# A change to a kernel

A Trainium2 kernel in raw Bass. Each change is traced through the code before it is run; then its result is given, and at the end why.

## The inputs

From the reference program:

~~~python
kernel_name = 'mk_gnn_preln_d2_gnn_r8_b230d1'
~~~

The reference program's inputs, by name, type and shape:

~~~text
x: float32 [6250, 256]
src: int32 [100000]
dst: int32 [100000]
edge_type_64: int32 [100000]
L0_gnn_w_in: float32 [256, 256]
L0_gnn_b_in: float32 [256]
L0_gnn_ln1_g: float32 [2, 256]
L0_gnn_ln1_b: float32 [2, 256]
L0_gnn_ln2_g: float32 [2, 256]
L0_gnn_ln2_b: float32 [2, 256]
L0_gnn_wq: float32 [2, 256, 256]
L0_gnn_bq: float32 [2, 256]
L0_gnn_wk: float32 [2, 256, 256]
L0_gnn_bk: float32 [2, 256]
L0_gnn_wv: float32 [2, 256, 256]
L0_gnn_bv: float32 [2, 256]
L0_gnn_wo: float32 [2, 256, 256]
L0_gnn_bo: float32 [2, 256]
L0_gnn_w1: float32 [2, 256, 1024]
L0_gnn_b1: float32 [2, 1024]
L0_gnn_w2: float32 [2, 1024, 256]
L0_gnn_b2: float32 [2, 256]
L1_gnn_query_emb: float32 [256]
L1_gnn_Wq: float32 [256, 256]
L1_gnn_bq: float32 [256]
L1_gnn_Wk: float32 [256, 256]
L1_gnn_bk: float32 [256]
L1_gnn_Wv: float32 [256, 256]
L1_gnn_bv: float32 [256]
L1_gnn_rel_w: float32 [64, 64]
L1_gnn_Wo: float32 [256, 256]
L1_gnn_bo: float32 [256]
L1_gnn_gamma: float32 [256]
L1_gnn_beta: float32 [256]
~~~

## The kernel

This version passes the check below. Parts that the changes do not touch are left out, as marked.

~~~python
from contextlib import ExitStack, nullcontext
import numpy as np
import concourse.bass as bass
from concourse import mybir
F32 = mybir.dt.float32
I32 = mybir.dt.int32
BF16 = mybir.dt.bfloat16
ALU = mybir.AluOpType
ACT = mybir.ActivationFunctionType
AX_X = mybir.AxisListType.X
P = 128
N = 6250
E = 100000
D = 256
F = 1024
NB = -(-N // P)
NPAD = NB * P
KD = D // P
KF = F // P
EP = -(-E // P)
EPAD = EP * P
CH = 4
CPS = 6
W = CH * CPS
KMAX = NB + E // W
HB = 17
NHB = EP // HB // 2
TYPES = 64
CLASSES = 64
SKIP = 8191
BIG = 3e38
EPS = 1e-5
# ... lines 33 to 38 stand in the diff
RING = 4
SETTLED = []
DEPTH = 3
SCATTER_LAG = 5
STORE_LAG = 5
def settle(eng):
    eng.sem_inc(SETTLED[0], 1)
class Steps:
    def __init__(self, eng, sem, base=0):
        self.eng, self.sem, self.base, self.n = eng, sem, base, 0
    def __call__(self, ins):
        self.n += 1
        ins.then_inc(self.sem, 1)
        self.eng.wait_ge(self.sem, self.base + self.n)
class Passed:
    def __init__(self, eng, semaphore, by=1):
        self.eng, self.semaphore, self.by = eng, semaphore, by
        self.count = eng.alloc_register()
        eng.reg_mov(self.count, 0)
    def wait(self):
        self.eng.reg_add(self.count, self.count, self.by)
        self.eng.wait_ge(self.semaphore, self.eng.snap(self.count, min_val=1))
def pick(eng, which, do, choices=(0, 1)):
    if isinstance(which, int):
# ... lines 63 to 68 left out
    with eng.If(which < choices[half]):
        pick(eng, which, do, choices[:half])
        eng.nop()
    with eng.Else():
        pick(eng, which, do, choices[half:])
        eng.nop()
def build(nc, x, src, dst, edge_type_64, w, out):
    with ExitStack() as ctx:
# ... lines 77 to 90 left out
        kv_dram = [dram(f"kv_dram{l}", [N, 2 * D]) for l in range(3)]
        rec_dram = [dram("rec_dram0", [NB, P, REC])] + [dram(f"rec_dram{l}", [NB, P, 4 * D]) for l in (1, 2)]
        kv = sb("kv", [P, 2 * W, 2 * D])
        arena = kv[:].rearrange("p a b -> p (a b)")
        used = [0]
        def carve(n, dt=F32, shape=None):
            words = n if dt != BF16 else -(-n // 2)
            view = arena[:, used[0]:used[0] + words].bitcast(dt)[:, 0:n]
            used[0] += words
            assert used[0] <= 2 * W * 2 * D
            return view
        ident = sb("ident", [P, P])
# ... lines 103 to 114 left out
        onehot = shared[:, 0:CPS * CH * TYPES // 2].bitcast(BF16).rearrange("p (c n) -> p c n", c=CPS)
        onehotT = shared[:, CPS * CH * TYPES // 2:CPS * CH * TYPES // 2 + P].bitcast(BF16).rearrange(
# ... lines 117 to 133 left out
        rec_out = sb("rec_out", [P, OUT_RING, REC])
        scatter_to = sb("scatter_to", [P, RING], I32)
        idx = sb("idx", [P, 2, W], I32)
        meta = sb("meta", [P, META_RING, 2 * W])
# ... lines 138 to 143 left out
        prod = sb("prod", [P, D])
# ... lines 145 to 167 left out
        ps_acc = pb("ps_acc", [P, 512])
        ps_big = pb("ps_big", [P, 2, 512])
        ps_rel = ps_big[:, :, 0:CH * TYPES]
# ... lines 171 to 181 left out
        EW = EP + W
# ... lines 183 to 196 left out
        before = carve(CLASSES * NB)
# ... lines 198 to 235 left out
        def bias_load(at, row):
            return bias_rest[:, at:at + D], row.rearrange("(a n) -> a n", a=1).broadcast_to([3, D])
# ... lines 238 to 266 left out
        with nc.Block() as block:
            @block.sync
            def _(sp):
# ... lines 270 to 276 left out
                with sp.Fori(0, NHB) as i:
# ... lines 278 to 303 left out
            def _(act):
                act.wait_ge(t_ld_edges, 32)
                settle(act)
                with act.Fori(0, NHB) as i:
                    for u in range(2):
                        with act.If(i >= 1):
                            act.wait_ge(t_winst[u], 16 * i)
                            settle(act)
                        for n in range(2):
                            at = edge_i[:, bass.ds(n * EW + (i * 2 + u) * HB, 1)]
                            at = bass.AP(tensor=at.tensor, offset=at.offset, ap=[at.ap[0], [1, HB], [1, W]])
                            ins = nc.scalar.copy(window_sb[u][:, :, n * W:(n + 1) * W], at)
                        ins.then_inc(t_win, 1)
            @block.tensor
            def _(pe):
# ... lines 319 to 321 left out
                with pe.Fori(0, NHB) as i:
                    for u in range(2):
                        pe.wait_ge(t_oh, i * 2 + u + 2)
                        for t in range(HB):
                            mm = nc.tensor.matmul(ps_w[:, 0:NB], oh_lo[u][:, t, :], oh_hi[u][:, t, :], start=False,
                                                  stop=False, skip_group_check=True)
                        mm.then_inc(t_hist, 1)
# ... lines 329 to 340 left out
                nc.tensor.transpose(ps_t[0:NB, 0, :], deg_rank, ident[:]).then_inc(t_degT, 1)
            @block.vector
            def _(dve):
# ... lines 344 to 357 left out
                nc.vector.tensor_scalar(ident[:], iota_f[:], part_f[:], None, ALU.is_equal)
# ... lines 359 to 368 left out
                counted = Passed(dve, t_hist)
                with dve.Fori(0, NHB) as i:
                    for u in range(2):
                        with dve.If(i >= 1):
                            counted.wait()
                            settle(dve)
                        at = bass.ds((i * 2 + u) * HB, HB)
                        nc.vector.tensor_tensor(
                            oh_lo[u], iota_b.unsqueeze(1).broadcast_to([P, HB, P]),
                            lo_b[:, at].unsqueeze(2).broadcast_to([P, HB, P]), ALU.is_equal)
                        nc.vector.tensor_tensor(
                            oh_hi[u], iota_b[:, 0:NB].unsqueeze(1).broadcast_to([P, HB, NB]),
                            hi_b[:, at].unsqueeze(2).broadcast_to([P, HB, NB]), ALU.is_equal).then_inc(t_oh, 1)
# ... lines 382 to 434 left out
                ceil_div(b0[:, 2:3], b0[:, 0:1], CH)
                ceil_div(b0[:, 3:4], b0[:, 2:3], CPS)
                step(nc.vector.tensor_scalar(b0[:, 4:5], b0[:, 3:4], -1.0, -float(CPS), ALU.add, ALU.mult))
# ... lines 438 to 446 left out
        class Blocks:
            def __init__(self, eng):
                self.eng = eng
                self.chunks = eng.alloc_register()
                self.rounds = eng.alloc_register()
                eng.reg_mov(self.chunks, 0)
                eng.reg_mov(self.rounds, 0)
            def next(self, b):
                def word(c, lo, hi):
                    sl = slice(2 * b + c, 2 * b + c + 1) if isinstance(b, int) else bass.ds(2 * b + c, 1)
                    return self.eng.value_load(block_row[0:1, sl], min_val=lo, max_val=hi)
                last, earlier = word(0, 1, CPS), word(1, 0, KMAX)
                before = [self.eng.snap(reg, min_val=0, max_val=most)
                          for reg, most in ((self.chunks, KMAX * CPS), (self.rounds, KMAX))]
                self.eng.reg_add(self.chunks, self.chunks, earlier * CPS + last)
                self.eng.reg_add(self.rounds, self.rounds, earlier + 1)
                return last, before[0], earlier, before[1]
        def round_number(k):
            return nc.s_assert_within(k, 0, KMAX - 1, skip_runtime_bounds_check_because="a block has a round per W edges of its fullest node at most")
        def behind(b, lag):
            return nc.s_assert_within(b - lag, 0, NB - 1 - lag, skip_runtime_bounds_check_because="runs only where b is at least the lag")
        def one(parity):
            return slice(parity, parity + 1) if isinstance(parity, int) else bass.ds(parity, 1)
# ... lines 470 to 482 left out
        def transposes(to, of, done):
            for c in range(KD):
                mm = nc.tensor.transpose(to[:, c, :], of[:, c * P:(c + 1) * P], ident[:])
            mm.then_inc(done, 1)
        def bias(to, at):
            nc.tensor.matmul(to, ones_rows[:], bias_parts[:, at:at + to.shape[-1]], start=True, stop=False)
        def project(to, ofT, wt, at, cols=(0, D)):
            a, z = cols
            bias(to, at + a)
            for c in range(KD):
                mm = nc.tensor.matmul(to, ofT[:, c, :], wt[:, c, a:z], start=False, stop=(c == KD - 1))
            return mm
# ... lines 495 to 516 left out
        def exists(b):
            return not isinstance(b, int) or 0 <= b < NB
        with nc.Block() as block:
            @block.sync
            def _(sp):
                blocks = Blocks(sp)
                with sp.Fori(0, NB) as b:
                    _, _, earlier, before_b = blocks.next(b)
                    with sp.Fori(0, earlier + 1) as j:
                        k = round_number(before_b + j)
                        sp.wait_ge(p_slot, k + 1)
                        sp.dma_start(slot_index[bass.ds(k, 1)].rearrange("a p w -> p (a w)"),
                                     flat(idx[:, one(k % 2), :])).then_inc(p_slotst, 16)
                        sp.dma_start(slot_meta[bass.ds(k, 1)].rearrange("a p w -> p (a w)"),
                                     flat(meta[:, one(k % 2), :])).then_inc(p_slotst, 16)
# ... lines 532 to 534 left out
            def _(pool):
                def gather_x(b):
                    def do(u):
                        pool.indirect_dma_start(
                            rec_in[:, u, AT_X:AT_X + D], None, x,
                            bass.IndirectOffsetOnAxis(ap=scatter_to[:, u:u + 1], axis=0),
                            bounds_check=N - 1, oob_is_err=False).then_inc(p_x[u % 2], 16)
# ... lines 542 to 544 left out
                def scatter_kv(b):
                    def do(u):
                        pool.indirect_dma_start(
                            kv_dram[0], bass.IndirectOffsetOnAxis(ap=scatter_to[:, u:u + 1], axis=0),
                            rec_in[:, u, AT_K:AT_K + 2 * D], None, bounds_check=N - 1,
                            oob_is_err=False).then_inc(p_kvst[u % 2], 16)
# ... lines 551 to 553 left out
                def gather_windows(k):
                    def do(u):
                        pool.indirect_dma_start(
                            window[:, u, :], None, windows, bass.IndirectOffsetOnAxis(ap=window_at[:, u:u + 1], axis=0),
                            bounds_check=EPAD - 1, oob_is_err=False).then_inc(p_win, 16)
# ... lines 559 to 561 left out
                def iteration(b):
# ... lines 563 to 567 left out
                    with pool.Fori(0, earlier + 1) as j:
                        gather_windows(before_b + j + 1)
                    pool.nop()
# ... lines 571 to 573 left out
                iteration(0)
                iteration(1)
                with pool.Fori(2, NB - 1) as b:
                    iteration(b)
                iteration(NB - 1)
# ... lines 579 to 583 left out
                pool.wait_ge(p_win, pool.snap(blocks.rounds, min_val=1) * 16 + 16)
                settle(pool)
            @block.vector
            def _(dve):
                def number_nodes(b):
                    if not isinstance(b, int) or b >= RING:
# ... lines 590 to 615 left out
                def slots(b, earlier, before_b):
                    with dve.Fori(0, earlier + 1) as j:
# ... lines 618 to 621 left out
                        with dve.If(j < earlier):
# ... lines 623 to 625 left out
                        with dve.Else():
# ... lines 627 to 629 left out
                        with dve.If(k >= 2):
                            stored.wait()
                            settle(dve)
                        m = flat(meta[:, one(k % 2), :])
# ... lines 634 to 640 left out
                        nc.vector.tensor_scalar(flat(idx[:, one(k % 2), :]), index_f[:], float(SKIP), None,
# ... lines 642 to 644 left out
                    dve.nop()
                def iteration(b):
# ... lines 647 to 659 left out
                    if exists(b):
                        slots(b, earlier, before_b)
                        if not isinstance(b, int) or b < 2 * W:
                            nc.vector.tensor_copy(kv[:, one(b), :].rearrange("p a (z d) -> p (a z) d", d=D),
                                                  zeros_b[:].unsqueeze(1).broadcast_to([P, 2, D]))
                stored = Passed(dve, p_slotst, 32)
# ... lines 666 to 669 left out
                for b in range(RING - 1):
                    iteration(b)
                with dve.Fori(RING - 1, NB - 1) as b:
                    iteration(b)
                iteration(NB - 1)
                iteration(NB)
            @block.scalar
            def _(act):
                def record(b):
# ... lines 679 to 682 left out
                    if not isinstance(b, int) or b:
# ... lines 684 to 686 left out
                def iteration(b):
# ... lines 688 to 711 left out
                iteration(0)
                iteration(1)
                with act.Fori(2, NB) as b:
                    iteration(b)
                iteration(NB)
# ... lines 717 to 719 left out
            def _(pe):
                def iteration(b):
# ... lines 722 to 725 left out
                        pe.wait_ge(p_xnb, b)
                        transposes(ps_t2, xnb, p_tb)
                    if exists(b):
                        pe.wait_ge(p_taT, b + 1)
                        project(ps_w[:, 0:D], xnaT, w_in, B_IN).then_inc(p_h, 1)
                    if exists(b - 1):
                        pe.wait_ge(p_tbT, b)
                        if not isinstance(b, int) or b >= 2:
                            pe.wait_ge(p_rec, b - 1)
                            settle(pe)
                        project_qkv(0, xnbT, p_qkv)
                iteration(0)
                iteration(1)
# ... lines 739 to 749 stand in the diff
            H = HEADS[l]
            DH = D // H
            scale = 1.0 / float(np.sqrt(DH))
            typed = l == 2
            by_rec = 32 if l == 1 else 16
            kept = AT_K if l == 0 else AT_V
            s = dict(between, **{name: sem(f"l{l}_{name}") for name in moved_by_dma})
            if l:
                with nc.Block() as block:
# ... lines 759 to 765 stand in the diff
            chunks = kv[:].rearrange("p (r s) d -> p r s d", s=CH)
            def last_round(counts):
                last, chunks_before, earlier, rounds_before = counts
                return (round_number(rounds_before + earlier), chunks_before + earlier * CPS, last)
            def iterate(eng, iteration, peeled=DEPTH):
                for b in range(peeled):
                    iteration(b)
                with eng.Fori(peeled, NB) as b:
                    iteration(b)
                for b in range(NB, NB + DEPTH):
                    iteration(b)
            def earlier_rounds(eng, counts, do):
                _, chunks_before, earlier, rounds_before = counts
                with eng.If(earlier > 0):
                    with eng.Fori(0, earlier) as j:
                        do(round_number(rounds_before + j), chunks_before + j * CPS, CPS)
                    eng.nop()
            with nc.Block() as block:
                @block.sync
                def _(sp):
# ... lines 786 to 796 stand in the diff
                            settle(sp)
                        sp.dma_start(flat(idx[:, one(k % 2), :]),
                                     slot_index[bass.ds(k, 1)].rearrange("a p w -> p (a w)")).then_inc(s["idx"], 16)
                        with sp.If(k >= META_RING):
                            scored.wait()
                            settle(sp)
                        with sp.If(k >= 1):
                            sp.wait_ge(s["meta"], 16 * k)
                            settle(sp)
                        sp.dma_start(flat(meta[:, one(k % META_RING), :]),
                                     slot_meta[bass.ds(k, 1)].rearrange("a p w -> p (a w)")).then_inc(s["meta"], 16)
                    def load_record(b):
                        def load(a, z, of):
                            sp.dma_start(flat(rec_in[:, one(b % RING), a:z]), of).then_inc(s["rec"], 16)
                        with sp.If(b >= RING):
                            released.wait()
                            settle(sp)
                        with sp.If(b >= 1):
                            sp.wait_ge(s["rec"], by_rec * b)
# ... lines 816 to 825 left out
                    with sp.Fori(0, NB) as b:
# ... lines 827 to 829 left out
                        with sp.If(earlier > 0):
                            with sp.Fori(0, earlier) as j:
                                load_slots(round_number(rounds_before + j + 1))
                            sp.nop()
                @block.gpsimd
                def _(pool):
                    summed, recorded = Passed(pool, s["summed"]), Passed(pool, s["recq"])
                    scattered, stored = Passed(pool, s["scat"], 16), Passed(pool, s["recst"], 16)
                    def scatter(b):
                        def do(u):
                            if typed:
# ... lines 841 to 843 left out
                            pool.indirect_dma_start(
                                to, bass.IndirectOffsetOnAxis(ap=scatter_to[:, u:u + 1], axis=0), of, None,
                                bounds_check=N - 1, oob_is_err=False).then_inc(s["scat"], 16)
                        recorded.wait()
                        settle(pool)
                        with pool.If(b >= 1) if not isinstance(b, int) else nullcontext():
                            scattered.wait()
                            settle(pool)
                        pick(pool, b % OUT_RING, do, range(OUT_RING))
                        if typed:
                            return
                        with pool.If(b >= 1) if not isinstance(b, int) else nullcontext():
                            stored.wait()
                            settle(pool)
                        pool.dma_start(rec_dram[l + 1][one(b)].rearrange("a p n -> p (a n)"),
# ... lines 859 to 872 stand in the diff
                                gather(c)
                            pool.nop()
                    blocks = Blocks(pool)
                    with pool.Fori(0, NB) as b:
                        counts = blocks.next(b)
# ... lines 878 to 886 stand in the diff
                        with pool.If(b >= SCATTER_LAG):
                            scatter(behind(b, SCATTER_LAG))
                            pool.nop()
                    for b in range(NB - SCATTER_LAG, NB):
                        scatter(b)
                    scattered.wait()
                    settle(pool)
                    if not typed:
                        stored.wait()
                        settle(pool)
                @block.vector
                def _(dve):
                    def rel_onehots(k, chunk0, filled):
                        types = flat(meta[:, one(k % META_RING), W:2 * W])
                        dve.wait_ge(s["meta"], 16 * (k + 1))
                        settle(dve)
                        with dve.Fori(0, filled) as c:
                            at = types_slice(types, c)
                            nc.vector.tensor_tensor(
                                onehot[:, one(c), :].rearrange("p a (s n) -> p (a s) n", n=TYPES),
                                iota_f[:, 0:TYPES].unsqueeze(1).broadcast_to([P, CH, TYPES]),
                                at.unsqueeze(2).broadcast_to([P, CH, TYPES]), ALU.is_equal).then_inc(s["oh"], 1)
                        dve.nop()
                    def types_slice(types, c):
                        return types[:, bass.ds(c * CH, CH)]
                    def chunk_of(k, c, z):
# ... lines 913 to 926 stand in the diff
                            nc.vector.tensor_tensor(
                                at, at, rel_of(chunk0 + c).unsqueeze(2).broadcast_to([P, CH, H, DH]),
                                ALU.add).then_inc(s["relk"], 1)
                        def products(c):
                            if typed:
                                dve.wait_ge(s["relk"], chunk0 + c + 1)
                            at = chunk_of(k, c, 0)
# ... lines 934 to 967 stand in the diff
                        step(nc.vector.tensor_tensor(smw[:, 0:W * H].rearrange("p (s h) -> p s h", h=H),
                                                     scw.rearrange("p (s h) -> p s h", h=H), cap, ALU.min))
                        step(nc.vector.tensor_reduce(mrun[:, 0:H], smw.rearrange("p (s h) -> p h s", h=H), AX_X,
                                                     ALU.max))
                        view = smw.rearrange("p (s h) -> p s h", h=H)
                        nc.vector.tensor_tensor(view, view, mrun[:, 0:H].unsqueeze(1).broadcast_to([P, W + 1, H]),
                                                ALU.subtract).then_inc(s["to_exp"], 1)
                    def rescale(step, b, k):
                        dve.wait_ge(s["exped"], k + 1)
                        dve.wait_ge(s["acc"], k + b + 1)
                        alpha = exw[:, W * H:]
                        step(nc.vector.tensor_tensor(
                            acc_scaled[:].rearrange("p (h d) -> p h d", h=H), acc[:].rearrange("p (h d) -> p h d", h=H),
                            alpha.unsqueeze(2).broadcast_to([P, H, DH]), ALU.mult))
                        step(nc.vector.tensor_tensor(alpha, alpha, zrun[:, 0:H], ALU.mult))
                        nc.vector.tensor_reduce(zrun[:, 0:H], exw.rearrange("p (s h) -> p h s", h=H), AX_X,
                                                ALU.add).then_inc(s["scaled"], 1)
                    def weigh(k, chunk0, filled):
                        with dve.Fori(0, filled) as c:
                            at = chunk_of(k, c, 1).rearrange("p s (h d) -> p s h d", h=H)
                            wt = exw[:, bass.ds(c * (CH * H), CH * H)].rearrange("p (s h) -> p s h", h=H)
                            nc.vector.tensor_tensor(at, at, wt.unsqueeze(3).broadcast_to([P, CH, H, DH]),
                                                    ALU.mult).then_inc(s["weighted"], 1)
                        dve.nop()
                    def start(b):
                        dve.wait_ge(s["rec"], by_rec * (b + 1))
                        r = rec_in[:, one(b % RING), :]
                        step = Steps(dve, s["start"], b * (1 if typed else 2))
                        if typed:
                            nc.vector.memset(mrun[:], -1e37)
                            step(nc.vector.memset(zrun[:], 0.0))
                        else:
                            nc.vector.memset(zrun[:], 1.0)
                            step(nc.vector.tensor_tensor(prod[:], flat(r[:, :, AT_Q:AT_Q + D]), flat(r[:, :, AT_K:AT_K + D]), ALU.mult))
                            step(nc.vector.tensor_reduce(mrun[:, 0:H], prod[:].rearrange("p (h d) -> p h d", h=H),
                                                         AX_X, ALU.add))
                    def weight_sums(b, k):
                        step = Steps(dve, s["norm"], b * 2)
                        dve.wait_ge(s["scaled"], k + 1)
                        if typed:
# ... lines 1008 to 1012 left out
                    def finish(b, rounds):
# ... lines 1014 to 1017 left out
                        if typed:
                            ins.then_inc(s["mixed"], 1)
                            dve.wait_ge(s["mixed"], b + 1)
                            ins = nc.vector.scalar_tensor_tensor(
                                out=agg[:], in0=flat(rec_in[:, one(b % RING), AT_V:AT_V + D]), scalar=no_edge[:, one(b)],
                                in1=agg[:], op0=ALU.mult, op1=ALU.add)
                        ins.then_inc(s["agg"], 1)
                    def residual(b):
                        step = Steps(dve, s["residual"], b * 2)
                        dve.wait_ge(s["w"], b + 1)
                        step(nc.vector.tensor_tensor(h1[:], flat(rec_in[:, one(b % RING), AT_H:AT_H + D]),
                                                     ps_t2_w[:, D:2 * D],
                                                     ALU.add))
                        stats(step, 0, h1[:], s["var1"])
                    def second(b):
                        step = Steps(dve, s["second"], b * (1 if typed else 2))
# ... lines 1034 to 1043 stand in the diff
                            step(nc.vector.tensor_tensor(xna[:], xna[:], gamma[:], ALU.mult))
                            nc.vector.tensor_tensor(xnb[:], beta[:], x_in, ALU.add).then_inc(s["outx"], 1)
                            dve.wait_ge(s["outx"], b + 1)
                            nc.vector.tensor_tensor(flat(to[:, :, 0:D]), xna[:], xnb[:], ALU.add).then_inc(s["recq"], 1)
                            return
                        dve.wait_ge(s["f2"], b + 1)
                        if l == 0:
                            h = flat(to[:, :, AT_H:AT_H + D])
                            step(nc.vector.tensor_tensor(h, h1[:], ps_w[:, D:2 * D], ALU.add))
                            stats(step, 1, h, s["var2"])
                        else:
                            step(nc.vector.tensor_tensor(h1[:], h1[:], ps_w[:, D:2 * D], ALU.add))
                            x1 = flat(to[:, :, AT_X:AT_X + D])
                            nc.vector.tensor_tensor(x1, h1[:], x_in, ALU.add).then_inc(s["outx"], 1)
# ... lines 1058 to 1065 left out
                    def iteration(b):
# ... lines 1067 to 1069 left out
                        if exists(b):
# ... lines 1071 to 1076 left out
                            def whole(k, chunk0, filled):
                                extra = Steps(dve, s["round"], dve.snap(extras, min_val=0))
                                if typed:
# ... lines 1080 to 1084 left out
                                dve.reg_add(extras, extras, 4)
                            late = exists(b - 1) and not typed
                            earlier = counts[2]
                            if late:
                                settle(dve)
                                with dve.If(earlier > 0):
# ... lines 1091 to 1096 left out
                            if typed:
                                rel_onehots(k, chunk0, filled)
                            def finish_late():
                                settle(dve)
                                with dve.If(earlier == 0):
# ... lines 1102 to 1104 left out
                            maxima(last, k, chunk0, filled)
                        else:
                            if exists(b - 1):
                                finish(b - 1, dve.snap(blocks.rounds, min_val=1))
                            second_part()
                        if exists(b - 1):
                            residual(b - 1)
                        if exists(b):
                            rescale(last, b, k)
                        if exists(b - 2) and not typed:
                            scales2(b - 2)
                        if exists(b - 1):
                            scales1(b - 1)
# ... lines 1118 to 1130 stand in the diff
                        act.wait_ge(s["summed"], k + 1)
                        nc.scalar.copy(acc[:], ps_acc[:, 0:D]).then_inc(s["acc"], 1)
                    def turn_sums(b):
                        act.wait_ge(s["aggT"], b + 1)
                        nc.scalar.copy(aggT[:], ps_t).then_inc(s["aggTs"], 1)
                    def exp_round(k):
                        act.wait_ge(s["to_exp"], k + 1)
                        nc.scalar.activation(exw, smw, ACT.Exp, scale=scale).then_inc(s["exped"], 1)
                    def onehots(chunk0, filled):
                        with act.Fori(0, filled) as c:
                            act.wait_ge(s["ohT"], chunk0 + c + 1)
                            nc.scalar.copy(onehotT, ps_oh).then_inc(s["ohTs"], 1)
                        act.nop()
                    def start(b):
                        act.wait_ge(s["rec"], by_rec * (b + 1))
                        if not isinstance(b, int) or b:
                            act.wait_ge(s["agg"], b)
                            settle(act)
                        if typed:
# ... lines 1150 to 1167 left out
                    def normed2(b):
                        to = rec_out[:, one(b % OUT_RING), :]
# ... lines 1170 to 1188 left out
                    def record(b):
                        to = rec_out[:, one(b % OUT_RING), :]
# ... lines 1191 to 1193 left out
                    def iteration(b):
                        if exists(b - 2) and not typed:
                            feed_forward(b - 2)
                        if exists(b - 3) and not typed:
                            turn_normed(b - 3)
                        if exists(b - 2) and not typed:
                            hidden(b - 2)
                        if exists(b):
                            counts = blocks.next(b)
                            k, chunk0, filled = last_round(counts)
                            start(b)
                        if exists(b - 1):
                            turn_sums(b - 1)
                        if exists(b):
                            def whole(k, chunk0, filled):
                                if typed:
                                    onehots(chunk0, filled)
                                exp_round(k)
                                sum_out(k)
                            earlier_rounds(act, counts, whole)
                            if typed:
                                onehots(chunk0, filled)
                            exp_round(k)
                        if exists(b - 2) and not typed:
                            act.wait_ge(s["var2"], b - 1)
                            deviation(1, s["sd2"])
                        if exists(b - 1):
                            act.wait_ge(s["var1"], b)
                            deviation(0, s["sd1"])
                        if exists(b - 2) and not typed:
                            normed2(b - 2)
                        if exists(b - 1):
                            normed1(b - 1)
                        if exists(b - 3) and not typed:
                            record(b - 3)
                        if exists(b):
                            sum_out(k)
                    blocks = Blocks(act)
                    iterate(act, iteration)
                @block.tensor
                def _(pe):
                    def sums(k, chunk0, filled):
                        pe.wait_ge(s["scaled"], k + 1)
                        nc.tensor.matmul(ps_acc[:, 0:D], ident[:], acc_scaled[:], start=True, stop=False,
                                         skip_group_check=True)
                        with pe.Fori(0, filled) as c:
# ... lines 1240 to 1247 stand in the diff
                        with pe.Fori(0, filled) as c:
                            n = chunk0 + c
                            pe.wait_ge(s["oh"], n + 1)
                            for pair in range(2):
                                mm = nc.tensor.transpose(ps_oh[:, pair, :],
                                                         flat(onehot[:, one(c), pair * P:(pair + 1) * P]), ident_b[:])
                            mm.then_inc(s["ohT"], 1)
                            pe.wait_ge(s["ohTs"], n + 1)
                            settle(pe)
                            with pe.If(n >= 2):
                                read.wait()
                                settle(pe)
                            for pair in range(2):
                                for part in range(3):
                                    mm = nc.tensor.matmul(
                                        flat(ps_rel[:, one(n % 2), pair * P:(pair + 1) * P]), onehotT[:, pair, :],
                                        rel_part[:, part, :], start=(part == 0), stop=(part == 2))
                            mm.then_inc(s["relp"], 1)
                        pe.nop()
# ... lines 1267 to 1275 left out
                    def feed_forward(b):
                        pe.wait_ge(s["xTs1"], b + 1)
                        if l == 1:
                            pe.wait_ge(s["wload"], 32)
                            settle(pe)
                        for f in range(KF):
                            to = ps_big[:, f // 4, (f % 4) * P:(f % 4 + 1) * P]
                            for c in range(KD):
                                mm = nc.tensor.matmul(to, w_1[:, c, f * P:(f + 1) * P], xnaT[:, c, :],
                                                      start=(c == 0), stop=(c == KD - 1))
                            if f % 4 == 3:
                                mm.then_inc(s["f1"], 1)
                    def feed_out(b):
                        to = ps_w[:, D:2 * D]
                        bias(to, B_2 + l * D)
                        for f in range(KF):
                            pe.wait_ge(s["g"], b * KF + f + 1)
                            mm = nc.tensor.matmul(to, gT[:, f, :], w_2[:, f, :], start=False, stop=(f == KF - 1))
                        mm.then_inc(s["f2"], 1)
# ... lines 1295 to 1297 left out
                    def next_qkv(b):
                        pe.wait_ge(s["xTs2"], b + 1)
                        if not isinstance(b, int) or b:
# ... lines 1301 to 1303 left out
                    def iteration(b):
                        if exists(b - 2) and not typed:
                            turn_hidden(b - 2)
                        if exists(b - 3) and not typed:
                            turn_normed(b - 3)
                        if exists(b - 2) and not typed:
# ... lines 1310 to 1312 left out
                        if exists(b - 2) and not typed:
                            feed_out(b - 2)
                        if exists(b - 3) and not typed:
# ... lines 1316 to 1318 left out
                            project_sums(b - 1)
                        if exists(b - 3) and not typed:
                            next_qkv(b - 3)
                        if exists(b):
                            counts = blocks.next(b)
                            k, chunk0, filled = last_round(counts)
                            def whole(k, chunk0, filled):
                                if typed:
                                    relations(chunk0, filled)
                                sums(k, chunk0, filled)
                            earlier_rounds(pe, counts, whole)
                            if typed:
                                relations(chunk0, filled)
# ... lines 1332 to 1337 stand in the diff
_WEIGHTS = [
    "L0_gnn_w_in", "L0_gnn_b_in", "L0_gnn_ln1_g", "L0_gnn_ln1_b", "L0_gnn_ln2_g", "L0_gnn_ln2_b", "L0_gnn_wq",
    "L0_gnn_bq", "L0_gnn_wk", "L0_gnn_bk", "L0_gnn_wv", "L0_gnn_bv", "L0_gnn_wo", "L0_gnn_bo", "L0_gnn_w1",
    "L0_gnn_b1", "L0_gnn_w2", "L0_gnn_b2", "L1_gnn_query_emb", "L1_gnn_Wq", "L1_gnn_bq", "L1_gnn_Wk", "L1_gnn_bk",
    "L1_gnn_Wv", "L1_gnn_bv", "L1_gnn_rel_w", "L1_gnn_Wo", "L1_gnn_bo", "L1_gnn_gamma", "L1_gnn_beta",
]
def kernel(**inputs):
    import concourse.bacc as bacc
    from concourse.bass_utils import run_bass_kernel_spmd
    nc = bacc.Bacc("TRN2", target_bir_lowering=False, num_devices=1)
    arrays, aps = {}, {}
    def give(name, a):
        arrays[f"in_{name}"] = a
# ... lines 1351 to 1361 left out
    out = nc.dram_tensor("out", (N, D), F32, kind="ExternalOutput").ap()
# ... lines 1363 to 1365 left out
~~~

## The check

Each version is built for the chip and then run in the instruction-level simulator with its race detector on. The run must end, and the outputs must be finite and agree with the reference within bounds. A version can fail by a data race, a semaphore race, a deadlock, NaN or inf, wrong values, a read of memory that it has not written, or a refusal by the build. The simulator fills memory that was never written with NaN and refuses most reads of bytes that still belong to an earlier tile. The race detector takes semaphore waits and drains, with what follows from them, as order. Queue order serves between TensorE's matmuls and transposes, except in the row-tile case below; on another engine it does not order a compute instruction's write after an earlier compute instruction's read, whatever the distance. It also counts as data races, when nothing orders them, two engines on one PSUM bank and 32-partition quadrant, reads included; two matmuls from different row tiles of one tiling mode into one bank and quadrant; and two Pool instructions in which different Q7 cores both read or both write the same 16 partitions, the cores being counted from each operand's start partition. A wait on an engine's compute instruction covers its earlier compute instructions. Most reads of SBUF or PSUM bytes last written under another tensor's name are refused, padding included.

## Change 1, to the kernel above

~~~diff
--- before.py
+++ after.py
@@ -33,6 +33,8 @@
 REC = 5 * D
 AT_K, AT_V, AT_Q, AT_H, AT_X = (n * D for n in range(5))
 OUT_RING = 3
+LANDED = 16 * CH
+BESIDE = 2
 META_RING = 4
 assert EP == HB * NHB * 2 and NB == 49
 HEADS = [8, 8, 4]
@@ -739,11 +741,11 @@
                 with pe.Fori(2, NB) as b:
                     iteration(b)
                 iteration(NB)
-        moved_by_dma = ("idx", "meta", "kv0", "kv1", "rec", "recst", "scat", "wload")
+        moved_by_dma = ("idx", "meta", *(f"kv{c}" for c in range(CPS)), "rec", "recst", "scat", "wload")
         between = {name: sem(name) for name in (
             "mul", "score", "relk", "to_exp", "exped", "scaled", "weighted", "summed", "acc", "agg", "round", "start",
             "norm", "residual", "second", "scale1", "scale2", "aggT", "aggTs", "w", "var1", "sd1", "var2", "sd2", "rs1", "xn1", "xT1", "xTs1", "f1", "g", "f2", "rs2", "xn2", "xT2", "xTs2", "qkv", "recq", "oh", "ohT", "ohTs", "relp", "outx", "mixed", "last",
-            "arrived")}
+            "used", "taken")}
         numbers = sorted(handle.num for handle in between.values())
         assert numbers[-1] - numbers[0] == len(numbers) - 1
         for l in range(3):
@@ -759,7 +761,7 @@
                     @block.gpsimd
                     def _(pool):
                         pool.sem_clear(range(numbers[0], numbers[-1] + 1))
-            kv_sem = [s["kv0"], s["kv1"]]
+            kv_sem = [s[f"kv{c}"] for c in range(CPS)]
             scw = sc[:, 0:W * H]
             smw = sm[:, 0:(W + 1) * H]
             exw = ex[:, 0:(W + 1) * H]
@@ -786,11 +788,11 @@
                     if l == 1:
                         sp.dma_start(w_1[:], w["L0_gnn_w1"][1].rearrange("(c p) n -> p c n", p=P)).then_inc(s["wload"], 16)
                         sp.dma_start(w_2[:], w["L0_gnn_w2"][1].rearrange("(c p) n -> p c n", p=P)).then_inc(s["wload"], 16)
-                    arrived, scored = Passed(sp, s["arrived"]), Passed(sp, s["scaled"])
+                    looked_up, scored = Passed(sp, s["to_exp"]), Passed(sp, s["scaled"])
                     released = Passed(sp, s["outx" if l else "var1"])
                     def load_slots(k):
                         with sp.If(k >= 2):
-                            arrived.wait()
+                            looked_up.wait()
                             settle(sp)
                         with sp.If(k >= 1):
                             sp.wait_ge(s["idx"], 16 * k)
@@ -859,14 +861,17 @@
                                        flat(rec_out[:, one(b % OUT_RING), kept:kept + 4 * D])).then_inc(s["recst"], 16)
                     def gather_round(u, k, filled):
                         def gather(c):
+                            pool.wait_ge(s["used"], k * CPS + c + 1)
+                            settle(pool)
+                            pool.wait_ge(s["taken"], k * CPS + c + 1)
+                            settle(pool)
                             for slot in range(c * CH, (c + 1) * CH):
                                 pool.indirect_dma_start(
                                     kv[:, u * W + slot, :], None, kv_dram[l],
                                     bass.IndirectOffsetOnAxis(ap=idx[:, u, slot:slot + 1], axis=0),
-                                    bounds_check=N - 1, oob_is_err=False).then_inc(kv_sem[u], 16)
-                        gather(0)
-                        for c in range(1, CPS):
-                            if isinstance(filled, int):
+                                    bounds_check=N - 1, oob_is_err=False).then_inc(kv_sem[c], 16)
+                        for c in range(CPS):
+                            if c == 0 or isinstance(filled, int):
                                 gather(c)
                                 continue
                             with pool.If(filled > c):
@@ -878,9 +883,6 @@
                         def gathers(k, _, filled):
                             pool.wait_ge(s["idx"], 16 * (k + 1))
                             settle(pool)
-                            with pool.If(k >= 2):
-                                summed.wait()
-                                settle(pool)
                             pick(pool, k % 2, lambda u: gather_round(u, k, filled))
                         earlier_rounds(pool, counts, gathers)
                         gathers(*last_round(counts))
@@ -913,14 +915,9 @@
                         return chunks[:, one((k % 2) * CPS + c), :, z * D:(z + 1) * D].rearrange("p a s d -> p (a s) d")
                     def scores(b, k, chunk0, filled, meanwhile=lambda: None):
                         q = flat(rec_in[:, one(b % RING), AT_Q:AT_Q + D]).unsqueeze(1).broadcast_to([P, CH, D])
-                        for u in range(2):
-                            dve.reg_add(sent[u], sent[u], ((k + 1 + u) % 2) * (filled * (16 * CH)))
-                        for u in range(2):
-                            dve.wait_ge(kv_sem[u], dve.snap(sent[u], min_val=0))
-                            settle(dve)
-                        nc.vector.memset(prod[:, 0:1], 0.0).then_inc(s["arrived"], 1)
-                        if not typed:
-                            dve.wait_ge(s["meta"], 16 * (k + 1))
+                        def landed(c):
+                            landings[c].wait()
+                            dve.sem_inc(s["taken"], 1)
                         def add_relation(c):
                             dve.wait_ge(s["relp"], chunk0 + c + 1)
                             at = chunk_of(k, c, 0).rearrange("p s (h d) -> p s h d", h=H)
@@ -934,34 +931,44 @@
                             nc.vector.tensor_tensor(at, at, q, ALU.mult).then_inc(s["mul"], 1)
                         def head_sums(c):
                             dve.wait_ge(s["mul"], chunk0 + c + 1)
-                            if typed:
-                                settle(dve)
+                            settle(dve)
                             nc.vector.tensor_reduce(
                                 scw[:, slice(c * CH * H, (c + 1) * CH * H) if isinstance(c, int) else
                                     bass.ds(c * (CH * H), CH * H)].rearrange("p (s h) -> p s h", h=H),
                                 chunk_of(k, c, 0).rearrange("p s (h d) -> p s h d", h=H), AX_X,
                                 ALU.add).then_inc(s["score"], 1)
-                        if typed:
-                            add_relation(0)
-                        else:
-                            products(0)
-                        meanwhile()
-                        settle(dve)
-                        with dve.If(filled > 1) if not isinstance(filled, int) else nullcontext():
-                            with dve.Fori(1, filled) as c:
-                                if typed:
+                        def next_chunk(c):
+                            landed(c)
+                            if typed:
+                                if c:
                                     products(c - 1)
-                                    add_relation(c)
-                                else:
-                                    products(c)
+                                add_relation(c)
+                            else:
+                                products(c)
+                            if c:
                                 head_sums(c - 1)
-                            dve.nop()
+                        next_chunk(0)
+                        for c in range(1, CPS):
+                            if isinstance(filled, int):
+                                next_chunk(c)
+                            else:
+                                with dve.If(filled > c):
+                                    next_chunk(c)
+                                    dve.nop()
+                                with dve.Else():
+                                    dve.sem_inc(s["taken"], 1)
+                                    dve.nop()
+                            if c == BESIDE:
+                                meanwhile()
+                                settle(dve)
                         if typed:
                             products(filled - 1)
                         head_sums(filled - 1)
                     def rel_of(chunk):
                         return ps_rel[:, one(chunk % 2), :].rearrange("p a (s d) -> p (a s) d", d=TYPES)
                     def maxima(step, k, chunk0, filled):
+                        dve.wait_ge(s["meta"], 16 * (k + 1))
+                        settle(dve)
                         dve.wait_ge(s["score"], chunk0 + filled)
                         cap = flat(meta[:, one(k % META_RING), 0:W]).unsqueeze(2).broadcast_to([P, W, H])
                         nc.vector.tensor_copy(smw[:, W * H:], mrun[:, 0:H])
@@ -1034,10 +1041,13 @@
                         x_in = flat(rec_in[:, one(b % RING), AT_X:AT_X + D])
                         to = rec_out[:, one(b % OUT_RING), :]
                         if not isinstance(b, int) or b >= OUT_RING:
-                            scattered.wait()
-                            if not typed:
-                                stored.wait()
-                            settle(dve)
+                            with nullcontext() if isinstance(b, int) else dve.If(b >= OUT_RING):
+                                scattered.wait()
+                                settle(dve)
+                                if not typed:
+                                    stored.wait()
+                                    settle(dve)
+                                dve.nop()
                         nc.vector.tensor_copy(scatter_to[:, one(b % OUT_RING)], flat(node_rank[:, one(b), 0:1]))
                         if typed:
                             dve.wait_ge(s["xn1"], b + 1)
@@ -1118,13 +1128,13 @@
                         if exists(b):
                             weigh(k, chunk0, filled)
                             weight_sums(b, k)
-                    sent = [dve.alloc_register(f"l{l}_sent{u}") for u in range(2)]
                     extras = dve.alloc_register(f"l{l}_extras")
-                    for reg in (*sent, extras):
-                        dve.reg_mov(reg, 0)
+                    dve.reg_mov(extras, 0)
+                    landings = [Passed(dve, kv_sem[c], LANDED) for c in range(CPS)]
+                    dve.sem_inc(s["taken"], CPS)
                     scattered, stored = Passed(dve, s["scat"], 16), Passed(dve, s["recst"], 16)
                     blocks = Blocks(dve)
-                    iterate(dve, iteration, 2 + OUT_RING)
+                    iterate(dve, iteration)
                 @block.scalar
                 def _(act):
                     def sum_out(k):
@@ -1240,8 +1250,14 @@
                             pe.wait_ge(s["weighted"], chunk0 + c + 1)
                             at = chunks[:, one((k % 2) * CPS + c), :, D:2 * D]
                             for slot in range(CH):
-                                nc.tensor.matmul(ps_acc[:, 0:D], ident[:], at[:, :, slot, :].rearrange(
+                                mm = nc.tensor.matmul(ps_acc[:, 0:D], ident[:], at[:, :, slot, :].rearrange(
                                     "p a d -> p (a d)"), start=False, stop=False, skip_group_check=True)
+                            mm.then_inc(s["used"], 1)
+                        if not isinstance(filled, int):
+                            with pe.If(filled < CPS):
+                                with pe.Fori(filled, CPS):
+                                    pe.sem_inc(s["used"], 1)
+                                pe.nop()
                         nc.tensor.matmul(ps_acc[:, 0:32], ident_b[:], zeros_b[:, 0:32], start=False, stop=True,
                                          skip_group_check=True).then_inc(s["summed"], 1)
                     def relations(chunk0, filled):
@@ -1332,6 +1348,7 @@
                             sums(k, chunk0, filled)
                     if typed:
                         read = Passed(pe, s["relk"])
+                    pe.sem_inc(s["used"], 2 * CPS)
                     blocks = Blocks(pe)
                     iterate(pe, iteration)
         return locals()
~~~

### Trace

1. The hunks, in order.
- Constants `LANDED = 16 * CH` (64) and `BESIDE = 2`.
- Semaphores: `kv0`, `kv1` become `kv0`..`kv5` per layer. `arrived` goes, and `used` and `taken` come in.
- `kv_sem` is now indexed by chunk c, not by parity u.
- sync: the `idx` reload waits on `to_exp` instead of `arrived`.
- Pool: each chunk's gather waits on `used` and `taken`. The `summed` wait is removed.
- DVE `scores`: per-chunk landing, a static loop over six chunks, `meanwhile` moved to c = 2, the `prod` memset dropped, and the `meta` wait moved to `maxima`.
- DVE `second`: the ring wait is wrapped in `If`.
- DVE peel goes from 5 to 3. The `sent` registers become six `Passed`, and `taken` is seeded with 6.
- PE: `used` on each chunk's last matmul, `sem_inc` for missing chunks, and a seed of 12.

2. `used` arithmetic. Pool waits `used >= k*6 + c + 1`, and the seed is 12.
- Round 0 needs 1..6 and round 1 needs 7..12; both are met by the seed, as the two halves of `kv` start free.
- Round 2 chunk 0 needs 13, the first matmul group of round 0. Round 10 chunk 3 needs 64 = 12 + 48 + 4, round 8 chunk 3.
- Each round adds six: with `filled` = 4, four come from matmuls and two from `Fori(filled, CPS)`. An earlier round has int 6 and adds six directly.
- The count matches the slot `(k % 2) * CPS + c` in every case.

3. What does `used` cover for a gather that overwrites both K and V columns? The matmul follows `pe.wait_ge(s["weighted"], chunk0 + c + 1)`. On DVE `weigh` comes after `head_sums`, `maxima` and `rescale`, so a wait on that DVE instruction covers the earlier K reads and writes. The PE read of V is the incrementing matmul or one before it in its chunk. This closes for filled chunks.

4. Can a `pe.sem_inc(s["used"], 1)` overtake a matmul still running? With `filled` = 3, `used` gets three increments from matmuls and three from `sem_inc` right after, with no wait on completion. The Trainium skill's page "PSUM — Partial Sum Buffer" says an increment on a sequencer-only instruction may fire while an earlier matmul is in flight. On that reading a wait for the third count could be met by a filler. The check's stated rule is that a wait on an engine's compute instruction covers its earlier compute instructions, and that queue order serves between TensorE instructions; if `sem_inc` counts as such an instruction, PE's increments are in order. The printed lines do not show how `sem_inc` is lowered. Practically every last round with fewer than six chunks meets this spot, so it stays the main open risk.

5. `kv{c}` and `taken`. Round k chunk c issues four gathers of 16, or 64, and `landings[c].wait()` adds 64 only when the chunk is processed. Pool issues under `filled > c`, DVE under the same test, and chunk 0 always runs on both.
- `taken` starts at 6. Round 0 chunk 0 needs 1; round 1 chunk 0 needs 7, given by `landed(0)` of round 0; round 1 chunk 5 needs 12, given by its landing or by the `Else`.
- Thus only one round of increments is ever open on each `kv{c}`, and no later DMA can fill an earlier wait. All `taken` increments come from one instruction kind on one engine, each behind its wait. Closed.

6. `idx` reuse. `load_slots(k)` for k = 2 waits `to_exp >= 1`, and in general `to_exp >= k-1`, which is round k-2. `maxima` follows every `landed` of that round, so the gathers have finished reading the offsets. The removed memset wrote only `prod[:, 0:1]`; `start` rewrites all of `prod` before reducing it. Closed by `to_exp`.

7. Does removing `pool.If(k >= 2): summed.wait()` lose an order? It guarded slot reuse only, and step 3 replaces it chunk by chunk. The `meta` read in `maxima` has its own `wait_ge(s["meta"], 16 * (k + 1))` before `cap` is used. Typed rounds also wait in `rel_onehots`.

8. Can the new waits form a cycle? In DVE iteration b, `second(b-2)` needs scatter b-5, and Pool issues that after all gathers of block b. The last round k of block b needs `taken` of round k-1 and `used` of round k-2.
- With `earlier == 0` both come from earlier blocks: DVE finished k-1, and PE's `sums` for k-2 need only `scaled` and `weighted` already sent.
- With `earlier == 1`, `taken` of k-1 comes in the same block, so a wait in `second` ahead of the earlier rounds would block. The call site is among omitted lines; the printed `meanwhile` hook belongs to the last round, when k-1 has landed. Nothing printed shows a cycle.

9. `meanwhile` at c = 2. It stands outside the `If(filled > c)`, so it runs once whatever `filled` is. Before it DVE needs landings 0..2 at most, whose gathers do not depend on `finish(b-1)`. For the typed layer, `add_relation(0)` already preceded `meanwhile` and needed PE's `relp`, so no new wait on PE's early part of the iteration is added except chunks 1 and 2, which PE produces in the same `relations` loop; `relk` from `add_relation` feeds `read.wait()`. Closed.

10. Chunk order in the static loop. Untyped, `filled` = 3: products 0, products 1, sums 0, products 2, sums 1, then `head_sums(2)`. Typed: add 0; products 0, add 1, sums 0; products 1, add 2, sums 1; then products 2, sums 2. With `filled` = 1, only chunk 0 and the tail run. `mul` and `score` counts stay chunk0 + c + 1. Values are unchanged.

11. Peel of 3. Dynamic b starts at 3, so `second(b-2)` starts at 1, and `If(b >= OUT_RING)` keeps the first `scattered.wait()` at b = 3 with value 16, scatter 0, the last scatter from slot 0. The static tail also waits. The registers advance only inside the `If`, so counts agree.

12. Resources. Twelve more DMA semaphores over three layers, and one more in `between`; the total is not printed. Contiguity is asserted over `between`, which holds both new names, so `sem_clear` resets them between layers.

13. Weighing. Slot reuse, landing counts and offsets all agree by number. The riskiest new access is the gather into `kv` gated by `used`, closed by the matmul's own increment for filled chunks and, for the fillers, by PE queue order as the check takes it. A semaphore race there is the chief alternative, and a deadlock through omitted lines is second. The forecast leans to a pass.

Verdict before the run: it passes the check (chance of passing: 60 in 100).

### Result

The version failed with a semaphore race.

~~~text
SemaphoreRace: Pool (I-3111) waits for semaphore $198 used >= 19, which can be met by PE (I-6426) (incremented it to 19) and also by PE (I-6435) (incremented it to 21): on hardware the wait may pass after either.
~~~

## Trying a fix

Step 4 found it: Pool's `used >= 19` is round 3, chunk 0, owed by round 1's first chunk matmul (19), while 21 is likely the filler `pe.sem_inc(s["used"], 1)`. Fillers must follow completion of the round's counted matmuls, so PE has to wait for `used` first.

~~~diff
--- before.py
+++ after.py
@@ -1256,4 +1256,6 @@
                         if not isinstance(filled, int):
                             with pe.If(filled < CPS):
+                                pe.wait_ge(s["used"], k * CPS + 2 * CPS + filled)
+                                settle(pe)
                                 with pe.Fori(filled, CPS):
                                     pe.sem_inc(s["used"], 1)
~~~

Before round k the count is 12 + 6k, so the new wait is met exactly when its `filled` matmul increments have landed; every filler is then ordered after the increments Pool counted. Those matmuls need nothing later from PE, so no cycle arises. The dynamic sum resembles waits already present. The remaining risk is a fault in omitted lines, or a race between sequencer increments and later matmuls, on `used` or `taken`. Chance of passing: 77 in 100.

The patched version passed the check.

The run bears out the cause: with a PE wait before the fillers, the check passes (it was not run on a chip). The patch cures the fault. It gives up the overlap of a short last round's matmuls with PE's step to the closing matmul. The cause says "PE has to wait for `used` first"; a wait on `summed >= k + 1` with the fillers behind the closing matmul would, by the code, serve too.

## Why change 1 failed

Where every increment after the seed is of 1, as on `used`, an increment that a wait did not count is safe only when it is ordered after that wait or after the increments that it counted. Before the change Pool waited on `summed`, which one completing matmul per round raises.

A chip could be harmed too. The Trainium skill's PSUM page says semaphore operations run on the sequencer, which waits only for dispatch. A gather could then overwrite V rows a matmul still reads (not run).

The trace in hindsight. Step 4 found the spot and rightly left it as "the main open risk", but it gave weight to an argument that does not hold. It set against the PSUM page's warning the clause that "queue order serves between TensorE instructions". That clause orders memory accesses of matmuls; it does not make a sequencer increment wait for an engine instruction's completion. The false step is step 13, which took that argument as enough and counted the fillers as closed "by PE queue order as the check takes it", though it kept a semaphore race as the chief alternative.

The printed code was enough: between `mm.then_inc(s["used"], 1)` and `pe.sem_inc(s["used"], 1)` stands no wait on `summed` or on `used`.

Step 3's closing for filled chunks holds only if the count can come from no other source, so it falls at the spot that step 4 found, and with it step 7's sentence that step 3 replaces the `summed` wait chunk by chunk. Step 5's "each behind its wait" is false for the seed and for the `Else` arm, whose `dve.sem_inc(s["taken"], 1)` has no landing wait of its own; its count stands, as all `taken` increments are bare ones in DVE's program order and a skipped chunk has no gather to wait for. Step 2's totals are right, but a right total says nothing about which increment arrives first. The possible deadlock of step 8 was not met: the patched version leaves that order in place and passed.

To carry over. When a change pads a completion count with a bare `sem_inc`, check for each wait that does not count the padding that the padding is ordered after that wait or after the increments that it counts. Program order behind the engine instructions that raise the semaphore does not give this, since the PSUM page says sequencer operations wait only for dispatch.
